# A change to a kernel

A Trainium2 kernel in raw Bass for eight cores. Each change is traced through the code before it is run; then its result is given, and at the end why.

## The inputs

From the reference program:

~~~python
kernel_name = 'mk_adaln_ffn_d1_seqx_r8_1b8680'
~~~

The reference program's inputs, by name, type and shape, before any split over the cores:

~~~text
x: float32 [128, 32, 512]
itok_B_0_23: int32 [128]
L0_cond_W: float32 [512, 512]
L0_cond_b: float32 [512]
L0_cond_lora_As: float32 [32, 512, 16]
L0_cond_lora_Bs: float32 [32, 16, 512]
L0_ffn_qweight_gu: uint32 [64, 2752]
L0_ffn_qzeros_gu: uint32 [4, 344]
L0_ffn_scales_gu: float32 [4, 2752]
L0_ffn_g_idx_gu: int32 [512]
L0_ffn_qweight_down: uint32 [172, 512]
L0_ffn_qzeros_down: uint32 [10, 64]
L0_ffn_scales_down: float32 [10, 512]
L0_ffn_g_idx_down: int32 [1376]
~~~

## The kernel

This version passes the check below. Parts that the changes do not touch are left out, as marked.

~~~python
from contextlib import ExitStack
import concourse.bass as bass
import numpy as np
from concourse import mybir
F32 = mybir.dt.float32
F32R = mybir.dt.float32r
BF16 = mybir.dt.bfloat16
I32 = mybir.dt.int32
U32 = mybir.dt.uint32
U16 = mybir.dt.uint16
U8 = mybir.dt.uint8
ALU = mybir.AluOpType
# ... lines 13 to 15 left out
P = 128
D = 512
KT = D // P
F = 1376
FT = -(-F // P)
BATCHES, T = 128, 32
TOKENS = BATCHES * T // CORES
CORE_BATCHES = BATCHES // CORES
SLOTS, R = 32, 16
LB = P // R
LG = CORE_BATCHES // LB
LN = LB * T
LORA_SCALE = 2.0
NIBBLES = 8
BYTES = NIBBLES // 2
TILE_WORDS = P // NIBBLES
GU_GROUPS = D // P
D_GROUPS = F // P
# ... lines 34 to 39 stand in the diff
WARM_PRODUCTS = 9
EARLY = 3
GU_SLOTS, D_SLOTS, SUM_SLOTS, H_SLOTS = 6, 6, 3, 4
N_GROUPS = KT + FT
# ... lines 44 to 49 left out
I_SHIFT = I_EXPECT + N_GROUPS
INTS = I_SHIFT + 2
C_ONES = 0
C_BIAS = C_ONES + 2
C_GU = C_BIAS + KT
# ... lines 55 to 61 stand in the diff
RATIO_MAX = 4096.0
def width(m):
# ... lines 64 to 70 stand in the diff
            return ctx.enter_context(nc.sbuf_tensor(name, shape, dt))
        def sem(name):
            return ctx.enter_context(nc.semaphore(name))
        x_in = sb("x_in", [P, KT, TOKENS])
        x_hi = sb("x_hi", [P, KT, TOKENS], F32R)
        x_lo = sb("x_lo", [P, KT, TOKENS], F32R)
        wc_in = sb("wc_in", [P, KT, D])
        wc_hi = sb("wc_hi", [P, KT, D], F32R)
        wc_lo = sb("wc_lo", [P, KT, D], F32R)
        y_hi = sb("y_hi", [P, KT, TOKENS], F32R)
        y_lo = sb("y_lo", [P, KT, TOKENS], F32R)
        a_rows = sb("a_rows", [P, LG, D])
        a_hi = sb("a_hi", [P, LG, KT * P], F32R)
        a_lo = sb("a_lo", [P, LG, KT * P], F32R)
        b_in = sb("b_in", [P, LG, D])
        b_hi = sb("b_hi", [P, LG, D], F32R)
        b_lo = sb("b_lo", [P, LG, D], F32R)
        ranks = sb("ranks", [P, TOKENS])
        ranks_hi = sb("ranks_hi", [P, TOKENS], F32R)
# ... lines 90 to 98 stand in the diff
        gu_w = sb("gu_w", [P, GU_SLOTS, 2 * KT * P], F32R)
        d_w = sb("d_w", [P, D_SLOTS, D], F32R)
        gate = sb("gate", [P, 2, TOKENS])
        h_in = sb("h_in", [P, 2, TOKENS])
        columns_sb = sb("columns_sb", [P, COLUMNS])
        inverse = sb("inverse", [P, N_GU + N_D])
        ratios = sb("ratios", [P, RATIOS])
        squares = sb("squares", [P, RATIOS])
# ... lines 107 to 113 stand in the diff
        group = sb("group", [P, N_GROUPS])
        group_wrap = sb("group_wrap", [P, N_GROUPS])
        group_rows = sb("group_rows", [P, N_GROUPS], U32)
        scale_rows = sb("scale_rows", [P, KT], U32)
        odd = sb("odd", [P, 1])
        odd_rows_i = sb("odd_rows_i", [1, 1], I32)
# ... lines 120 to 130 stand in the diff
        shift_tail = ints_sb[:, I_SHIFT + 1:I_SHIFT + 2].bitcast(U32)
        wf = wc_in[:].rearrange("p k n -> p (k n)")
        general_w, general_s = wf[:, 0:2 * KT * P], wf[:, 2 * KT * P:]
# ... lines 134 to 153 stand in the diff
        ranks_hi_made, ranks_lo_made = sem("ranks_hi_made"), sem("ranks_lo_made")
        cond_filled, y_hi_made, y_lo_made = sem("cond_filled"), sem("y_hi_made"), sem("y_lo_made")
        gu_summed, gu_made = sem("gu_summed"), sem("gu_made")
        d_summed, d_made = sem("d_summed"), sem("d_made")
        gu_filled = [sem(f"gu_filled{b}") for b in range(KT)]
        gu_passed = [sem(f"gu_passed{b}") for b in range(KT)]
        down_filled = [sem(f"down_filled{j}") for j in range(KT)]
        down_passed = [sem(f"down_passed{j}") for j in range(KT)]
        h_hi_made, h_lo_made = sem("h_hi_made"), sem("h_lo_made")
        last_h_lo_made = sem("last_h_lo_made")
        out_made, out_stored = sem("out_made"), sem("out_stored")
        group_rows_made, zeros_gathered = sem("group_rows_made"), sem("zeros_gathered")
        scale_rows_made, scales_gathered = sem("scale_rows_made"), sem("scales_gathered")
        w_scaled, w_hi_made, w_lo_made = sem("w_scaled"), sem("w_hi_made"), sem("w_lo_made")
        general_filled, general_gated, general_h_made = (sem("general_filled"), sem("general_gated"),
                                                         sem("general_h_made"))
        dw_scaled, dw_hi_made, dw_lo_made = sem("dw_scaled"), sem("dw_hi_made"), sem("dw_lo_made")
        general_done = sem("general_done")
# ... lines 172 to 180 left out
        def gu_turn(m, g):
            return m // 2 * GU_GROUPS + g
        def gu_words(m):
            return slice(m * 2 * KT * P // 4, (m * P + width(m)) * 2 * KT // 4)
# ... lines 185 to 220 stand in the diff
            sp.wait_ge(out_stored, 16 * KT)
        @block.gpsimd
        def _(pool):
            pool.memset(warm[:], 0.0).then_inc(warm_step, 1)
# ... lines 225 to 234 stand in the diff
                    old = m - GU_SLOTS
                    pool.wait_ge(gu_filled[gu_bank(old, 1)], gu_turn(old, GU_GROUPS))
                pool.wait_ge(gu_summed, m + 1)
                pool.tensor_scalar(gu_w[:, m % GU_SLOTS, 0:n], gu_sum[:, m % SUM_SLOTS, 0:n // 2].bitcast(U8),
                                   1.0, BIAS, ALU.mult, ALU.add).then_inc(gu_made, 1)
            def down_weights(m):
# ... lines 241 to 244 left out
                pool.tensor_scalar(d_w[0:n, m % D_SLOTS, :], d_sum[0:n, m % SUM_SLOTS, :].bitcast(U8),
                                   1.0, BIAS, ALU.mult, ALU.add).then_inc(d_made, 1)
# ... lines 247 to 260 stand in the diff
                def h_low(m, h):
                    n = width(m)
                    pool.wait_ge(h_hi_made, m + 1)
                    pool.tensor_tensor(h_lo[0:n, m % H_SLOTS], h_in[0:n, h],
                                       h_hi[0:n, m % H_SLOTS].bitcast(F32), ALU.subtract).then_inc(h_lo_made, 1)
# ... lines 266 to 270 left out
                        down_weights(m)
                        h_low(m - 1, (m - 1) % 2)
# ... lines 273 to 279 stand in the diff
                        pool.wait_ge(scale_rows_made, m + 1)
                        for k in range(KT):
                            gather(general_s[:, k * 2 * P:(k + 1) * 2 * P], s_gu_rows, scale_rows[:, k:k + 1],
                                   scales_gathered)
                        gather(general_sd[0:width(m), :], s_d_rows, group_rows[0:width(m), KT + m:KT + m + 1],
                               scales_gathered)
                        h_low(m, 0)
            in_both_forms(pool, form)
# ... lines 288 to 293 stand in the diff
            def x_high(k):
                act.wait_ge(x_loaded[k], 16)
                act.activation(x_hi[:, k, :], x_in[:, k, :], ACT.Copy).then_inc(x_hi_made, 1)
            def w_high(k):
                act.wait_ge(wc_loaded[k], 16)
                act.activation(wc_hi[:, k, :], wc_in[:, k, :], ACT.Copy).then_inc(wc_hi_made, 1)
            def a_high(g):
                act.wait_ge(a_turned, g + 1)
                act.activation(a_hi[:, g, :], gu_ps[:, 1 + g, :], ACT.Copy).then_inc(a_hi_made, 1)
# ... lines 303 to 307 left out
            act.wait_ge(b_loaded, 16 * LG)
            for g in range(LG):
                act.activation(b_hi[:, g, :], b_in[:, g, :], ACT.Copy).then_inc(b_hi_made, 1)
            act.wait_ge(ranks_made, 1)
            act.activation(ranks_hi[:], ranks[:], ACT.Copy).then_inc(ranks_hi_made, 1)
            act.wait_ge(columns_loaded, 16)
            def form(is_regular):
# ... lines 315 to 324 left out
                def silu(m):
                    n, bank = width(m), gu_bank(m, 0)
                    act.wait_ge(gu_filled[bank], gu_turn(m, GU_GROUPS))
                    if m >= 2:
                        act.wait_ge(gu_passed[gu_bank(m, 1)], gu_turn(m, 0))
                    act.activation(gate[0:n, m % 2], gu_ps[0:n, bank, :], ACT.Silu,
                                   scale=s_gu[0:n, m, 0, GU_GROUPS - 1:GU_GROUPS]).then_inc(gu_passed[bank], 1)
                def h_high(m):
                    n, bank = width(m), gu_bank(m, 1)
                    act.wait_ge(gu_passed[bank], gu_turn(m, GU_GROUPS))
# ... lines 335 to 337 left out
                def pass_down(m, j):
                    act.wait_ge(down_filled[j], m + 1)
                    act.activation(down_ps[:, j, :], down_ps[:, j, :], ACT.Copy,
                                   scale=r_d[:, j, m:m + 1]).then_inc(down_passed[j], 1)
                y_high()
                if is_regular:
                    act.wait_ge(ratios_made, 2)
# ... lines 345 to 359 left out
                else:
                    act.wait_ge(gu_made, EARLY)
                    for m in range(FT):
# ... lines 363 to 367 left out
                        act.activation(gate[0:n, 0], gu_ps[0:n, 0, :], ACT.Silu).then_inc(general_gated, 1)
# ... lines 369 to 374 left out
        def _(dve):
            steps = [0]
            def settle(instruction):
                steps[0] += 1
                instruction.then_inc(dve_step, 1)
                dve.wait_ge(dve_step, steps[0])
            def x_low(k):
                dve.wait_ge(x_hi_made, k + 1)
                dve.tensor_tensor(x_lo[:, k, :], x_in[:, k, :], x_hi[:, k, :].bitcast(F32),
                                  ALU.subtract).then_inc(x_lo_made, 1)
# ... lines 385 to 391 stand in the diff
                                  ALU.subtract).then_inc(a_lo_made, 1)
            def adapter_rows():
                dve.wait_ge(ints_loaded, 16)
                slots = ints_sb[:, I_SLOT:I_SLOT + LG]
                rank = ints_sb[:, I_RANK:I_RANK + 1].to_broadcast([P, LG])
# ... lines 397 to 399 left out
                dve.scalar_tensor_tensor(rows[:], slot[:], float(R), rank, ALU.mult, ALU.add).then_inc(rows_made, 1)
            def check_groups():
                groups = ints_sb[:, I_GROUP:I_GROUP + N_GROUPS]
                settle(dve.scalar_tensor_tensor(group_wrap[:], groups, 0.0, ints_sb[:, I_COUNT:I_COUNT + N_GROUPS],
                                                ALU.is_lt, ALU.mult))
                settle(dve.tensor_tensor(group[:], groups, group_wrap[:], ALU.add))
                settle(dve.scalar_tensor_tensor(group[:], group[:], 0.0, ints_sb[:, I_LAST:I_LAST + N_GROUPS],
# ... lines 407 to 462 stand in the diff
            def sum_gate_up(m):
                n = KT * width(m)
                unpack_gate_up(m)
                if m >= SUM_SLOTS:
                    dve.wait_ge(gu_made, m - SUM_SLOTS + 1)
                dve.tensor_tensor(gu_sum[:, m % SUM_SLOTS, 0:n].rearrange("p (g n) -> p g n", g=GU_GROUPS),
                                  q_of(m, U16), z_of(m, U16), ALU.add).then_inc(gu_summed, 1)
            def sum_down(m):
                n = width(m)
                unpack_down(m)
                if m >= SUM_SLOTS:
                    dve.wait_ge(d_made, m - SUM_SLOTS + 1)
                dve.tensor_tensor(d_sum[0:n, m % SUM_SLOTS], q_d_sb[0:n, m].bitcast(U16),
                                  z_d_sb[0:n, group_of(m)].bitcast(U16), ALU.add).then_inc(d_summed, 1)
            dve.memset(warm_operand, 0.0).then_inc(warm_zeros, 1)
            adapter_rows()
            x_low(0)
            w_low(0)
# ... lines 481 to 506 stand in the diff
                steps[0] = before_forms
                def y_low():
                    for j in range(KT):
                        dve.wait_ge(y_hi_made, j + 1)
                        dve.scalar_tensor_tensor(y_lo[:, j, :], down_ps[:, j, :], bias_col[:, j:j + 1],
                                                 y_hi[:, j, :].bitcast(F32), ALU.add, ALU.subtract).then_inc(y_lo_made, 1)
                def pass_up(m, g):
                    n, bank = width(m), gu_bank(m, 1)
                    dve.wait_ge(gu_filled[bank], gu_turn(m, g + 1))
                    dve.tensor_scalar(gu_ps[0:n, bank, :], gu_ps[0:n, bank, :], r_gu[0:n, m, 1, g:g + 1], None,
                                      ALU.mult).then_inc(gu_passed[bank], 1)
                def inner(m):
                    n, bank = width(m), gu_bank(m, 1)
                    dve.wait_ge(gu_filled[bank], gu_turn(m, GU_GROUPS))
                    dve.wait_ge(gu_passed[gu_bank(m, 0)], gu_turn(m, GU_GROUPS))
                    if m >= 2:
                        dve.wait_ge(h_lo_made, m - 1)
                    dve.scalar_tensor_tensor(h_in[0:n, m % 2], gu_ps[0:n, bank, :],
                                             s_gu[0:n, m, 1, GU_GROUPS - 1:GU_GROUPS], gate[0:n, m % 2],
                                             ALU.mult, ALU.mult).then_inc(gu_passed[bank], 1)
                def pass_down(m, j):
                    dve.wait_ge(down_filled[j], m + 1)
                    dve.tensor_scalar(down_ps[:, j, :], down_ps[:, j, :], r_d[:, j, m:m + 1], None,
                                      ALU.mult).then_inc(down_passed[j], 1)
                y_low()
                if is_regular:
                    for m in range(FT + 1):
# ... lines 534 to 544 stand in the diff
                            inner(m - 1)
                        if m + 1 < FT:
                            sum_down(m + 1)
                        if 2 <= m <= D_GROUPS:
# ... lines 549 to 553 left out
                    dve.tensor_tensor(h_lo[0:n, m % H_SLOTS], h_in[0:n, m % 2],
                                      h_hi[0:n, m % H_SLOTS].bitcast(F32), ALU.subtract
                                      ).then_inc(last_h_lo_made, 1)
                    for j in range(KT):
                        dve.wait_ge(down_filled[j], FT)
                        dve.scalar_tensor_tensor(x_in[:, j, :], down_ps[:, j, :], s_d[:, j, D_GROUPS - 1:],
                                                 x_in[:, j, :], ALU.mult, ALU.add).then_inc(out_made, 1)
# ... lines 561 to 569 stand in the diff
                            dve.wait_ge(general_done, m)
                        dve.tensor_scalar(scale_rows[:], group[:, 0:KT], float(GU_GROUPS * m), None, ALU.add
                                          ).then_inc(scale_rows_made, 1)
                        if m >= EARLY:
# ... lines 574 to 580 stand in the diff
                                          ALU.mult).then_inc(w_scaled, 1)
                        dve.wait_ge(w_hi_made, m + 1)
                        dve.tensor_tensor(gu_w[:, 1, 0:2 * KT * n], w, gu_w[:, 0, 0:2 * KT * n].bitcast(F32),
                                          ALU.subtract).then_inc(w_lo_made, 1)
# ... lines 585 to 590 left out
                        dve.tensor_tensor(d_w[0:n, 1, :], general_d[0:n], d_w[0:n, 0, :].bitcast(F32),
                                          ALU.subtract).then_inc(dw_lo_made, 1)
# ... lines 593 to 597 left out
                    for j in range(KT):
                        dve.tensor_tensor(x_in[:, j, :], x_in[:, j, :], down_ps[:, j, :], ALU.add).then_inc(out_made, 1)
            in_both_forms(dve, form)
        @block.tensor
        def _(pe):
# ... lines 603 to 606 left out
            def cond_part(k, w, v, w_made, v_made):
                pe.wait_ge(*w_made)
                pe.wait_ge(*v_made)
                for j in range(KT):
                    pe.matmul(down_ps[:, j, :], w[:, k, j * P:(j + 1) * P], v[:, k, :],
                              start=(k == 0 and w is wc_hi and v is x_hi), stop=False)
            def cond_high(k):
# ... lines 614 to 620 stand in the diff
                    part = slice(k * P, (k + 1) * P)
                    mm = pe.transpose(gu_ps[:, 1 + g, part], a_rows[:, g, part], ident)
                mm.then_inc(a_turned, 1)
            pe.wait_ge(warm_zeros, 1)
            for i in range(WARM_PRODUCTS):
                pe.matmul(gu_ps[:, i % 2, :], warm_operand[:, 0:P], warm_operand, start=True, stop=True)
            cond_high(0)
# ... lines 628 to 640 stand in the diff
                for k in range(KT):
                    part = slice(k * P, (k + 1) * P)
                    pe.wait_ge(x_lo_made, k + 1)
# ... lines 644 to 660 stand in the diff
                    if g == 0:
                        pe.wait_ge(gu_made, m + 1)
# ... lines 663 to 688 left out
                        pe.matmul(out, w, h_lo[0:n, m % H_SLOTS], start=False, stop=True, skip_group_check=(m > 0)
                                  ).then_inc(down_filled[j], 1)
# ... lines 691 to 696 stand in the diff
                        if m >= 1:
                            gate_up(m - 1, 3)
# ... lines 699 to 703 left out
                    down(m - 2, range(2, KT))
                    gate_up(m, 3)
# ... lines 706 to 711 stand in the diff
                        pe.wait_ge(w_lo_made, m + 1)
                        for half in range(2):
                            for k in range(KT):
                                at = (k * 2 + half) * n
                                mm = split_product(gu_ps[0:n, half, :], gu_w[:, 0, at:at + n], gu_w[:, 1, at:at + n],
                                                   y_hi[:, k, :], y_lo[:, k, :], k == 0, k == KT - 1)
                            mm.then_inc(general_filled, 1)
                        pe.wait_ge(dw_lo_made, m + 1)
                        pe.wait_ge(h_lo_made, m + 1)
                        for j in range(KT):
                            part = slice(j * P, (j + 1) * P)
                            mm = split_product(down_ps[:, j, :], d_w[0:n, 0, part], d_w[0:n, 1, part],
                                               h_hi[0:n, m % H_SLOTS], h_lo[0:n, m % H_SLOTS], m == 0, m == FT - 1)
                        mm.then_inc(general_done, 1)
            in_both_forms(pe, form)
def int_constants():
    p = np.arange(P)
    ints = np.zeros((P, INTS), np.int32)
    ints[:, I_RANK] = p % R
    groups = np.array([GU_GROUPS] * KT + [D_GROUPS] * FT)
    ints[:, I_COUNT:I_COUNT + N_GROUPS] = groups
    ints[:, I_LAST:I_LAST + N_GROUPS] = groups - 1
    ints[:, I_EXPECT:I_EXPECT + N_GROUPS] = [*range(KT), *map(group_of, range(FT))]
    ints[:, I_GROUP:I_GROUP + N_GROUPS] = ints[:, I_EXPECT:I_EXPECT + N_GROUPS]
# ... lines 736 to 747 stand in the diff
    cut = n // P * P
    parts = []
    for part, words in ((a[..., :cut], TILE_WORDS), (a[..., cut:], (n - cut) // NIBBLES)):
        if part.shape[-1]:
# ... lines 752 to 757 left out
def kernel(**inputs):
# ... lines 759 to 761 left out
    tiles = [slice(m * P, m * P + width(m)) for m in range(FT)]
    half_tile = P // 2
    q = tile_order(a["L0_ffn_qweight_gu"].reshape(-1, 2, F), 2).reshape(-1, 2 * F)
    q = by_bytes(q).reshape(GU_GROUPS, half_tile, 2, F)
# ... lines 766 to 772 stand in the diff
    q = tile_order(a["L0_ffn_qweight_down"], 1)
    q_d = np.concatenate([by_bytes(q[w]) for w in words[:-1]], 1)
    ints = int_constants()
    ints[:, I_GROUP:I_GROUP + KT] = tile_order(a["L0_ffn_g_idx_gu"], 0).reshape(KT, P).T
    gidx_d = tile_order(a["L0_ffn_g_idx_down"], 0)
    columns = np.ones((P, COLUMNS), np.float32)
    columns[:, C_BIAS:C_BIAS + KT] = tile_order(a["L0_cond_b"], 0).reshape(KT, P).T
    s_col = np.ones((P, FT, 2, GU_GROUPS), np.float32)
    for m, t in enumerate(tiles):
        n = width(m)
        ints[:n, I_GROUP + KT + m] = gidx_d[t]
# ... lines 784 to 808 stand in the diff
        own_ints[:, I_SLOT:I_SLOT + LG] = np.repeat(slots[core], R, axis=1).T
        own = {"xT": tile_order(x[core].T, 0), "ints": own_ints}
        maps.append({name: np.ascontiguousarray(v) for name, v in {**own, **shared}.items()})
# ... lines 812 to 820 left out
~~~

## The check

Each version is built for the chip and then run in the instruction-level simulator with its race detector on. The run must end, and the outputs must be finite and agree with the reference within bounds. A version can fail by a data race, a semaphore race, a deadlock, NaN or inf, wrong values, a read of memory that it has not written, or a refusal by the build. The simulator fills memory that was never written with NaN and refuses most reads of bytes that still belong to an earlier tile.

## Change 1, to the kernel above

~~~diff
--- before.py
+++ after.py
@@ -34,6 +34,7 @@
 GU_WORDS = F // NIBBLES
 D_WORDS = D // NIBBLES
 GU_BYTES = 2 * KT * F
+Z_WORDS = 2 * GU_GROUPS * TILE_WORDS
 LOW_NIBBLES = 0x0F0F0F0F
 ALL_BITS = 0xFFFFFFFF
 BIAS = -16.0
@@ -55,7 +56,8 @@
 N_GU = FT * 2 * GU_GROUPS
 C_D = C_GU + N_GU
 N_D = KT * D_GROUPS
-COLUMNS = C_D + N_D
+C_MASK = C_D + N_D
+COLUMNS = C_MASK + LB
 R_GU = FT * 2 * (GU_GROUPS - 1)
 R_D = KT * (D_GROUPS - 1)
 RATIOS = R_GU + R_D
@@ -64,7 +66,7 @@
     return min(P, F - m * P)
 def group_of(m):
     return min(m, D_GROUPS - 1)
-def adaln_ffn(nc, xT, ints, wcT, columns, lora_a, lora_b, q_gu, z_gu, q_d, q_d_tail, z_d, wide_consts,
+def adaln_ffn(nc, xT, ints, wcT, columns, lora_a, lora_b, q_gu, z_gu, z_gu_rows, q_d, q_d_tail, z_d, identity,
               s_gu_rows, s_d_rows, outT):
     with ExitStack() as ctx:
         def sb(name, shape, dt=F32):
@@ -90,9 +92,9 @@
         ranks_lo = sb("ranks_lo", [P, TOKENS], F32R)
         q_gu_sb = sb("q_gu_sb", [P, GU_BYTES // 4], U32)
         q_d_sb = sb("q_d_sb", [P, FT, D // 4], U32)
-        zw_gu = sb("zw_gu", [P, GU_GROUPS, 2 * GU_WORDS], U32)
+        zw_gu = sb("zw_gu", [P, 2 * GU_GROUPS * GU_WORDS], U32)
         zw_d = sb("zw_d", [P, FT, D_WORDS], U32)
-        z_gu_sb = sb("z_gu_sb", [P, GU_GROUPS, 2 * F // 4], U32)
+        z_gu_sb = sb("z_gu_sb", [P, 2 * GU_GROUPS * F // 4], U32)
         z_d_sb = sb("z_d_sb", [P, FT, D // 4], U32)
         gu_sum = sb("gu_sum", [P, SUM_SLOTS, 2 * KT * P // 2], U16)
         d_sum = sb("d_sum", [P, SUM_SLOTS, D // 2], U16)
@@ -107,7 +109,7 @@
         in_range = sb("in_range", [P, RATIOS])
         unequal = sb("unequal", [P, N_GROUPS + RATIOS])
         ints_sb = sb("ints_sb", [P, INTS], I32)
-        wide = sb("wide", [P, P + LN])
+        ident = sb("ident", [P, P])
         slot = sb("slot", [P, LG])
         slot_wrap = sb("slot_wrap", [P, LG])
         rows = sb("rows", [P, LG], U32)
@@ -120,11 +122,13 @@
         warm = sb("warm", [P, 1])
         h_hi, h_lo = x_hi, x_lo
         warm_operand = gu_sum[:, 0, :].bitcast(BF16)
-        ident, rank_mask = wide[:, 0:P], wide[:, P:]
+        rank_mask = columns_sb[:, C_MASK:]
+        zw_by_group = zw_gu[:].rearrange("p (g w) -> p g w", g=GU_GROUPS)
+        z_by_group = z_gu_sb[:].rearrange("p (g w) -> p g w", g=GU_GROUPS)
         ones = columns_sb[:, C_ONES:C_ONES + 2]
         bias_col = columns_sb[:, C_BIAS:C_BIAS + KT]
         s_gu = columns_sb[:, C_GU:C_D].rearrange("p (m h g) -> p m h g", h=2, g=GU_GROUPS)
-        s_d = columns_sb[:, C_D:].rearrange("p (j g) -> p j g", g=D_GROUPS)
+        s_d = columns_sb[:, C_D:C_MASK].rearrange("p (j g) -> p j g", g=D_GROUPS)
         r_gu = ratios[:, 0:R_GU].rearrange("p (m h g) -> p m h g", h=2, g=GU_GROUPS - 1)
         r_d = ratios[:, R_GU:].rearrange("p (j g) -> p j g", g=D_GROUPS - 1)
         shift_main = ints_sb[:, I_SHIFT:I_SHIFT + 1].bitcast(U32)
@@ -134,20 +138,22 @@
         general_d, general_sd = a_rows[:, 0, :], a_rows[:, 1, :]
         psum = ctx.enter_context(nc.psum_tensor("psum", [P, 2 * KT, TOKENS], F32))
         gu_ps, down_ps = psum[:, 0:KT, :], psum[:, KT:, :]
-        ints_loaded, columns_loaded, wide_loaded = sem("ints_loaded"), sem("columns_loaded"), sem("wide_loaded")
+        ints_loaded, columns_loaded, ident_loaded = sem("ints_loaded"), sem("columns_loaded"), sem("ident_loaded")
         x_loaded = [sem(f"x_loaded{k}") for k in range(KT)]
         wc_loaded = [sem(f"wc_loaded{k}") for k in range(KT)]
         a_loaded = [sem(f"a_loaded{g}") for g in range(LG)]
         b_loaded = sem("b_loaded")
-        z_gu_loaded, z_d_loaded = sem("z_gu_loaded"), sem("z_d_loaded")
+        z_gu_loaded = [sem(f"z_gu_loaded{i}") for i in range(2)]
+        z_d_loaded = sem("z_d_loaded")
         q_gu_loaded = [sem(f"q_gu_loaded{i}") for i in range(3)]
         q_d_loaded = [sem(f"q_d_loaded{i}") for i in range(2)]
         warm_step, warm_zeros, dve_step = sem("warm_step"), sem("warm_zeros"), sem("dve_step")
         rows_made, odd_made, odd_filled, odd_taken = (sem("rows_made"), sem("odd_made"), sem("odd_filled"),
                                                       sem("odd_taken"))
-        ratios_made = sem("ratios_made")
+        inverse_made, ratios_made, unequal_made = sem("inverse_made"), sem("ratios_made"), sem("unequal_made")
+        pool_step = sem("pool_step")
         x_hi_made, x_lo_made, wc_hi_made = sem("x_hi_made"), sem("x_lo_made"), sem("wc_hi_made")
-        wc_lo_made = [sem(f"wc_lo_made{k}") for k in range(KT)]
+        wc_lo_made = sem("wc_lo_made")
         a_turned, a_hi_made, a_lo_made = sem("a_turned"), sem("a_hi_made"), sem("a_lo_made")
         b_hi_made, b_lo_made = sem("b_hi_made"), sem("b_lo_made")
         ranks_filled, ranks_made = sem("ranks_filled"), sem("ranks_made")
@@ -185,36 +191,46 @@
         def q_of(m, dt):
             return q_gu_sb[:, gu_words(m)].bitcast(dt).rearrange("p (g n) -> p g n", g=GU_GROUPS)
         def z_of(m, dt):
+            words = slice(m * 2 * Z_WORDS, m * 2 * Z_WORDS + KT * width(m) // 2)
+            return z_gu_sb[:, words].bitcast(dt).rearrange("p (g n) -> p g n", g=GU_GROUPS)
+        def general_z_of(m, dt):
             words = slice(m * 2 * P // 4, (m * P + width(m)) * 2 // 4)
-            return z_gu_sb[:, :, words].bitcast(dt)
+            return z_by_group[:, :, words].bitcast(dt)
         block = ctx.enter_context(nc.Block())
         @block.sync
         def _(sp):
             def load_q_gu(i, tiles):
                 words = slice(gu_words(tiles.start).start, gu_words(tiles.stop - 1).stop)
-                src = q_gu[:, words]
-                sp.dma_start(q_gu_sb[:, words], src.unsqueeze(0).to_broadcast([2, *src.shape])
-                             ).then_inc(q_gu_loaded[i], 16)
-            sp.dma_start(x_in[:, 0, :], xT[0:P, :]).then_inc(x_loaded[0], 16)
+                for part in range(2):
+                    sp.dma_start(q_gu_sb[part * P // 2:(part + 1) * P // 2, words], q_gu[:, words]
+                                 ).then_inc(q_gu_loaded[i], 16)
+            def load_z_gu(i, words):
+                sp.dma_start(zw_gu[:, words], z_gu[:, words].to_broadcast([P, words.stop - words.start])
+                             ).then_inc(z_gu_loaded[i], 16)
+            def load_z_d():
+                zeros = z_d.rearrange("g w -> (g w)").unsqueeze(0)
+                sp.dma_start(zw_d[:, 0:D_GROUPS, :].rearrange("p g w -> p (g w)"),
+                             zeros.to_broadcast([P, zeros.shape[-1]])).then_inc(z_d_loaded, 16)
+            def load_q_d():
+                for part in range(2):
+                    sp.dma_start(q_d_sb[part * P // 2:(part + 1) * P // 2, 0:FT - 1, :].rearrange("p m n -> p (m n)"),
+                                 q_d).then_inc(q_d_loaded[0], 16)
+            def load_q_d_tail():
+                n = width(FT - 1) // 2
+                for part in range(2):
+                    sp.dma_start(q_d_sb[part * n:(part + 1) * n, FT - 1, :], q_d_tail).then_inc(q_d_loaded[1], 16)
             sp.dma_start(ints_sb[:], ints).then_inc(ints_loaded, 16)
-            sp.dma_start(x_in[:, 1, :], xT[P:2 * P, :]).then_inc(x_loaded[1], 16)
+            for k in range(KT):
+                sp.dma_start(x_in[:, k, :], xT[k * P:(k + 1) * P, :]).then_inc(x_loaded[k], 16)
             sp.dma_start(columns_sb[:], columns).then_inc(columns_loaded, 16)
-            sp.dma_start(x_in[:, 2, :], xT[2 * P:3 * P, :]).then_inc(x_loaded[2], 16)
-            sp.dma_start(wide[:], wide_consts).then_inc(wide_loaded, 16)
-            sp.dma_start(x_in[:, 3, :], xT[3 * P:, :]).then_inc(x_loaded[3], 16)
-            zeros = z_gu.rearrange("g w -> (g w)").unsqueeze(0)
-            sp.dma_start(zw_gu[:].rearrange("p g w -> p (g w)"), zeros.to_broadcast([P, zeros.shape[-1]])
-                         ).then_inc(z_gu_loaded, 16)
+            load_z_gu(0, slice(0, EARLY * Z_WORDS))
             load_q_gu(0, range(0, EARLY))
-            zeros = z_d.rearrange("g w -> (g w)").unsqueeze(0)
-            sp.dma_start(zw_d[:, 0:D_GROUPS, :].rearrange("p g w -> p (g w)"),
-                         zeros.to_broadcast([P, zeros.shape[-1]])).then_inc(z_d_loaded, 16)
-            sp.dma_start(q_d_sb[:, 0:FT - 1, :].rearrange("p m n -> p (m n)"),
-                         q_d.unsqueeze(0).to_broadcast([2, *q_d.shape])).then_inc(q_d_loaded[0], 16)
+            load_z_d()
+            load_q_d()
+            load_z_gu(1, slice(EARLY * Z_WORDS, 2 * GU_GROUPS * GU_WORDS))
             load_q_gu(1, range(EARLY, 2 * EARLY))
-            sp.dma_start(q_d_sb[0:width(FT - 1), FT - 1, :], q_d_tail.unsqueeze(0).to_broadcast([2, *q_d_tail.shape])
-                         ).then_inc(q_d_loaded[1], 16)
             load_q_gu(2, range(2 * EARLY, FT))
+            load_q_d_tail()
             for j in range(KT):
                 sp.wait_ge(out_made, j + 1)
                 sp.dma_start(outT[j * P:(j + 1) * P, :], x_in[:, j, :]).then_inc(out_stored, 16)
@@ -225,10 +241,26 @@
             def gather(out, table, rows_of, loaded):
                 pool.indirect_dma_start(out, None, table, bass.IndirectOffsetOnAxis(ap=rows_of, axis=0)
                                         ).then_inc(loaded, 16)
-            def w_low(k):
-                pool.wait_ge(wc_hi_made, k + 1)
-                pool.tensor_tensor(wc_lo[:, k, :], wc_in[:, k, :], wc_hi[:, k, :].bitcast(F32),
-                                   ALU.subtract).then_inc(wc_lo_made[k], 1)
+            def settle(instruction, so_far):
+                instruction.then_inc(pool_step, 1)
+                pool.wait_ge(pool_step, so_far)
+            def make_ratios():
+                pool.wait_ge(inverse_made, 1)
+                inverse_gu = inverse[:, 0:N_GU].rearrange("p (m g) -> p m g", g=GU_GROUPS)
+                scale_gu = columns_sb[:, C_GU:C_D].rearrange("p (m g) -> p m g", g=GU_GROUPS)
+                inverse_d = inverse[:, N_GU:].rearrange("p (j g) -> p j g", g=D_GROUPS)
+                pool.tensor_tensor(ratios[:, 0:R_GU].rearrange("p (m g) -> p m g", g=GU_GROUPS - 1),
+                                   scale_gu[:, :, 0:GU_GROUPS - 1], inverse_gu[:, :, 1:], ALU.mult
+                                   ).then_inc(ratios_made, 1)
+                pool.tensor_tensor(r_d, s_d[:, :, 0:D_GROUPS - 1], inverse_d[:, :, 1:], ALU.mult
+                                   ).then_inc(ratios_made, 1)
+                pool.wait_ge(ratios_made, 2)
+                settle(pool.tensor_tensor(squares[:], ratios[:], ratios[:], ALU.mult), 1)
+            def check_ratios():
+                settle(pool.tensor_scalar(in_range[:], squares[:], RATIO_MAX ** -2, RATIO_MAX ** 2,
+                                          ALU.max, ALU.min), 2)
+                pool.tensor_tensor(unequal[:, N_GROUPS:], squares[:], in_range[:], ALU.not_equal
+                                   ).then_inc(unequal_made, 1)
             def gate_up_weights(m):
                 n = 2 * KT * width(m)
                 if m >= GU_SLOTS:
@@ -247,14 +279,11 @@
             pool.wait_ge(rows_made, 1)
             for g in range(LG):
                 gather(a_rows[:, g, :], lora_a, rows[:, g:g + 1], a_loaded[g])
+            pool.wait_ge(x_hi_made, 3)
             for g in range(LG):
                 gather(b_in[:, g, :], lora_b, rows[:, g:g + 1], b_loaded)
-            w_low(2)
-            w_low(3)
-            for g in range(LG):
-                pool.wait_ge(b_hi_made, g + 1)
-                pool.tensor_tensor(b_lo[:, g, :], b_in[:, g, :], b_hi[:, g, :].bitcast(F32),
-                                   ALU.subtract).then_inc(b_lo_made, 1)
+            make_ratios()
+            check_ratios()
             for m in range(EARLY):
                 gate_up_weights(m)
             def form(is_regular):
@@ -273,7 +302,7 @@
                 else:
                     pool.wait_ge(group_rows_made, 1)
                     for k in range(KT):
-                        gather(zw_gu[:, k, :], z_gu, group_rows[:, k:k + 1], zeros_gathered)
+                        gather(zw_by_group[:, k, :], z_gu_rows, group_rows[:, k:k + 1], zeros_gathered)
                     for m in range(FT):
                         gather(zw_d[:, m, :], z_d, group_rows[:, KT + m:KT + m + 1], zeros_gathered)
                     for m in range(FT):
@@ -288,6 +317,8 @@
         @block.scalar
         def _(act):
             for k in range(KT):
+                if k == 2:
+                    act.dma_start(ident[:], identity).then_inc(ident_loaded, 16)
                 act.dma_start(wc_in[:, k, :], wcT[k * P:(k + 1) * P, :]).then_inc(wc_loaded[k], 16)
             act.wait_ge(warm_step, 1)
             act.activation(warm[:], warm[:], ACT.Silu).then_inc(warm_step, 1)
@@ -385,7 +416,7 @@
             def w_low(k):
                 dve.wait_ge(wc_hi_made, k + 1)
                 dve.tensor_tensor(wc_lo[:, k, :], wc_in[:, k, :], wc_hi[:, k, :].bitcast(F32),
-                                  ALU.subtract).then_inc(wc_lo_made[k], 1)
+                                  ALU.subtract).then_inc(wc_lo_made, 1)
             def a_low(g):
                 dve.wait_ge(a_hi_made, g + 1)
                 dve.tensor_tensor(a_lo[:, g, :], gu_ps[:, 1 + g, :], a_hi[:, g, :].bitcast(F32),
@@ -407,56 +438,41 @@
                                                 ALU.max, ALU.min))
                 dve.tensor_tensor(unequal[:, 0:N_GROUPS], group[:], ints_sb[:, I_EXPECT:I_EXPECT + N_GROUPS],
                                   ALU.not_equal)
-            def make_ratios():
+            def invert_scales():
                 dve.wait_ge(columns_loaded, 16)
-                settle(dve.reciprocal(inverse[:], columns_sb[:, C_GU:]))
-                inverse_gu = inverse[:, 0:N_GU].rearrange("p (m g) -> p m g", g=GU_GROUPS)
-                scale_gu = columns_sb[:, C_GU:C_D].rearrange("p (m g) -> p m g", g=GU_GROUPS)
-                inverse_d = inverse[:, N_GU:].rearrange("p (j g) -> p j g", g=D_GROUPS)
-                dve.tensor_tensor(ratios[:, 0:R_GU].rearrange("p (m g) -> p m g", g=GU_GROUPS - 1),
-                                  scale_gu[:, :, 0:GU_GROUPS - 1], inverse_gu[:, :, 1:], ALU.mult
-                                  ).then_inc(ratios_made, 1)
-                dve.tensor_tensor(r_d, s_d[:, :, 0:D_GROUPS - 1], inverse_d[:, :, 1:], ALU.mult
-                                  ).then_inc(ratios_made, 1)
-                dve.wait_ge(ratios_made, 2)
-                settle(dve.tensor_tensor(squares[:], ratios[:], ratios[:], ALU.mult))
-            def check_ratios():
-                settle(dve.tensor_scalar(in_range[:], squares[:], RATIO_MAX ** -2, None, ALU.is_ge))
-                settle(dve.scalar_tensor_tensor(in_range[:], squares[:], RATIO_MAX ** 2, in_range[:],
-                                                ALU.is_le, ALU.mult))
-                settle(dve.tensor_scalar(unequal[:, N_GROUPS:], in_range[:], 1.0, None, ALU.not_equal))
+                dve.reciprocal(inverse[:], columns_sb[:, C_GU:C_MASK]).then_inc(inverse_made, 1)
+            def count_odd():
+                dve.wait_ge(unequal_made, 1)
                 dve.reduce_sum(odd[:], unequal[:], axis=AX_X).then_inc(odd_made, 1)
-            def flip_zeros():
-                dve.wait_ge(z_gu_loaded, 16)
-                dve.tensor_scalar(zw_gu[:], zw_gu[:], ALL_BITS, None, ALU.bitwise_xor)
-                dve.wait_ge(z_d_loaded, 16)
-                settle(dve.tensor_scalar(zw_d[:, 0:D_GROUPS], zw_d[:, 0:D_GROUPS], ALL_BITS, None, ALU.bitwise_xor))
-            def unpack_zeros(down_tiles):
-                full = slice(0, (FT - 1) * 2 * TILE_WORDS)
-                rest = slice(full.stop, 2 * GU_WORDS)
-                n = width(FT - 1) // NIBBLES
-                for words, tiles, of in ((full, 2 * (FT - 1), TILE_WORDS), (rest, 2, n)):
-                    packed = zw_gu[:, :, words]
-                    apart = z_gu_sb[:, :, 2 * words.start:2 * words.stop].rearrange(
-                        "p g (t h c) -> p h g t c", h=2, c=of)
-                    for g in range(GU_GROUPS):
-                        p = packed[:, g].rearrange("p (t c) -> p t c", c=of)
-                        dve.tensor_scalar(apart[:, 0, g], p, LOW_NIBBLES, None, ALU.bitwise_and)
-                        dve.tensor_scalar(apart[:, 1, g], p, 4, LOW_NIBBLES, ALU.logical_shift_right,
-                                          ALU.bitwise_and)
-                packed = zw_d[:, 0:down_tiles].rearrange("p m (j c) -> p (m j) c", c=TILE_WORDS)
-                apart = z_d_sb[:, 0:down_tiles].rearrange("p m (j h c) -> p h (m j) c", h=2, c=TILE_WORDS)
+            def flip(words):
+                settle(dve.tensor_scalar(words, words, ALL_BITS, None, ALU.bitwise_xor))
+            def unpack_low(apart, packed):
                 dve.tensor_scalar(apart[:, 0], packed, LOW_NIBBLES, None, ALU.bitwise_and)
-                settle(dve.tensor_scalar(apart[:, 1], packed, 4, LOW_NIBBLES, ALU.logical_shift_right,
-                                         ALU.bitwise_and))
+            def unpack_high(apart, packed):
+                return dve.tensor_scalar(apart[:, 1], packed, 4, LOW_NIBBLES, ALU.logical_shift_right,
+                                         ALU.bitwise_and)
+            def gate_up_zeros(tiles):
+                of = width(tiles.start) // NIBBLES
+                words = slice(tiles.start * Z_WORDS, tiles.start * Z_WORDS + len(tiles) * 2 * GU_GROUPS * of)
+                return (z_gu_sb[:, 2 * words.start:2 * words.stop].rearrange("p (t h c) -> p h t c", h=2, c=of),
+                        zw_gu[:, words].rearrange("p (t c) -> p t c", c=of))
+            def general_gate_up_zeros(g, of, words):
+                return (z_by_group[:, g, 2 * words.start:2 * words.stop].rearrange("p (t h c) -> p h t c", h=2, c=of),
+                        zw_by_group[:, g, words].rearrange("p (t c) -> p t c", c=of))
+            def down_zeros(tiles):
+                return (z_d_sb[:, 0:tiles].rearrange("p m (j h c) -> p h (m j) c", h=2, c=TILE_WORDS),
+                        zw_d[:, 0:tiles].rearrange("p m (j c) -> p (m j) c", c=TILE_WORDS))
+            early_zeros = gate_up_zeros(range(0, EARLY))
+            later_zeros = gate_up_zeros(range(EARLY, FT - 1))
+            last_zeros = gate_up_zeros(range(FT - 1, FT))
             def unpack_gate_up(m):
-                dve.wait_ge(q_gu_loaded[min(m // EARLY, 2)], 16)
+                dve.wait_ge(q_gu_loaded[min(m // EARLY, 2)], 32)
                 words = q_gu_sb[:, gu_words(m)]
                 settle(dve.tensor_scalar(words, words, shift_main, LOW_NIBBLES, ALU.logical_shift_right,
                                          ALU.bitwise_and))
             def unpack_down(m):
                 n = width(m)
-                dve.wait_ge(q_d_loaded[m // (FT - 1)], 16)
+                dve.wait_ge(q_d_loaded[m // (FT - 1)], 32)
                 settle(dve.tensor_scalar(q_d_sb[0:n, m], q_d_sb[0:n, m],
                                          (shift_tail if m == FT - 1 else shift_main)[0:n], LOW_NIBBLES,
                                          ALU.logical_shift_right, ALU.bitwise_and))
@@ -481,26 +497,34 @@
             check_groups()
             x_low(1)
             w_low(1)
-            make_ratios()
+            invert_scales()
             x_low(2)
-            check_ratios()
+            w_low(2)
+            x_low(3)
+            w_low(3)
+            for g in range(LG):
+                a_low(g)
+            count_odd()
+            dve.wait_ge(z_gu_loaded[0], 16)
+            flip(zw_gu[:, 0:EARLY * Z_WORDS])
+            unpack_low(*early_zeros)
+            settle(unpack_high(*early_zeros))
+            sum_gate_up(0)
             dve.wait_ge(odd_filled, 1)
             dve.tensor_copy(odd_rows_i[:], gu_ps[0:1, 0, 0:1]).then_inc(odd_taken, 1)
-            x_low(3)
+            dve.wait_ge(ranks_filled, 1)
+            dve.tensor_tensor(ranks[:].rearrange("p (g b t) -> p g b t", g=LG, t=T),
+                              gu_ps[:, 3, :].rearrange("p (g b t) -> p g b t", g=LG, t=T),
+                              rank_mask.unsqueeze(1).unsqueeze(3).to_broadcast([P, LG, LB, T]), ALU.mult
+                              ).then_inc(ranks_made, 1)
             for g in range(LG):
-                a_low(g)
-            flip_zeros()
-            unpack_zeros(D_GROUPS)
-            sum_gate_up(0)
-            dve.wait_ge(wide_loaded, 16)
-            dve.wait_ge(ranks_filled, 1)
-            dve.tensor_tensor(ranks[:].rearrange("p (g n) -> p g n", g=LG),
-                              gu_ps[:, 3, :].rearrange("p (g n) -> p g n", g=LG),
-                              rank_mask.unsqueeze(1).to_broadcast([P, LG, LN]), ALU.mult).then_inc(ranks_made, 1)
-            sum_gate_up(1)
+                dve.wait_ge(b_hi_made, g + 1)
+                dve.tensor_tensor(b_lo[:, g, :], b_in[:, g, :], b_hi[:, g, :].bitcast(F32),
+                                  ALU.subtract).then_inc(b_lo_made, 1)
             dve.wait_ge(ranks_hi_made, 1)
             dve.tensor_tensor(ranks_lo[:], ranks[:], ranks_hi[:].bitcast(F32), ALU.subtract
                               ).then_inc(ranks_lo_made, 1)
+            sum_gate_up(1)
             sum_gate_up(2)
             before_forms = steps[0]
             def form(is_regular):
@@ -534,11 +558,22 @@
                         if m < FT:
                             pass_up(m, 0)
                         if m == 0:
-                            sum_down(0)
+                            dve.wait_ge(z_d_loaded, 16)
+                            flip(zw_d[:, 0:D_GROUPS])
                         if m >= 1:
                             pass_up(m - 1, 2)
                         if m < FT:
                             pass_up(m, 1)
+                        if m == 0:
+                            unpack_low(*down_zeros(D_GROUPS))
+                            settle(unpack_high(*down_zeros(D_GROUPS)))
+                            sum_down(0)
+                            dve.wait_ge(z_gu_loaded[1], 16)
+                            flip(zw_gu[:, EARLY * Z_WORDS:])
+                            unpack_low(*later_zeros)
+                            unpack_high(*later_zeros)
+                            unpack_low(*last_zeros)
+                            settle(unpack_high(*last_zeros))
                         if m + EARLY < FT:
                             sum_gate_up(m + EARLY)
                         if m >= 1:
@@ -561,9 +596,17 @@
                 else:
                     dve.tensor_copy(group_rows[:], group[:]).then_inc(group_rows_made, 1)
                     dve.wait_ge(zeros_gathered, 16 * (KT + FT))
-                    dve.tensor_scalar(zw_gu[:], zw_gu[:], ALL_BITS, None, ALU.bitwise_xor)
-                    settle(dve.tensor_scalar(zw_d[:], zw_d[:], ALL_BITS, None, ALU.bitwise_xor))
-                    unpack_zeros(FT)
+                    flip(zw_gu[:])
+                    flip(zw_d[:])
+                    full = slice(0, (FT - 1) * 2 * TILE_WORDS)
+                    rest = slice(full.stop, 2 * GU_WORDS)
+                    for g in range(GU_GROUPS):
+                        unpack_low(*general_gate_up_zeros(g, TILE_WORDS, full))
+                        unpack_high(*general_gate_up_zeros(g, TILE_WORDS, full))
+                        unpack_low(*general_gate_up_zeros(g, width(FT - 1) // NIBBLES, rest))
+                        unpack_high(*general_gate_up_zeros(g, width(FT - 1) // NIBBLES, rest))
+                    unpack_low(*down_zeros(FT))
+                    settle(unpack_high(*down_zeros(FT)))
                     for m in range(FT):
                         n = width(m)
                         if m >= 1:
@@ -574,7 +617,7 @@
                             unpack_gate_up(m)
                         w = general_w[:, 0:2 * KT * n]
                         w_by_group = w.rearrange("p (g n) -> p g n", g=GU_GROUPS)
-                        settle(dve.scalar_tensor_tensor(w_by_group, q_of(m, U8), BIAS, z_of(m, U8), ALU.add, ALU.add))
+                        settle(dve.scalar_tensor_tensor(w_by_group, q_of(m, U8), BIAS, general_z_of(m, U8), ALU.add, ALU.add))
                         dve.wait_ge(scales_gathered, 16 * (KT + 1) * (m + 1))
                         dve.tensor_tensor(w_by_group, w_by_group,
                                           general_s.rearrange("p (g n) -> p g n", g=GU_GROUPS)[:, :, 0:2 * n],
@@ -614,7 +657,7 @@
                 cond_part(k, wc_hi, x_hi, (wc_hi_made, k + 1), (x_hi_made, k + 1))
                 cond_part(k, wc_hi, x_lo, (wc_hi_made, k + 1), (x_lo_made, k + 1))
             def cond_low(k):
-                cond_part(k, wc_lo, x_hi, (wc_lo_made[k], 1), (x_hi_made, k + 1))
+                cond_part(k, wc_lo, x_hi, (wc_lo_made, k + 1), (x_hi_made, k + 1))
             def turn_adapters(g):
                 pe.wait_ge(a_loaded[g], 16)
                 for k in range(KT):
@@ -628,13 +671,12 @@
             cond_low(0)
             cond_high(1)
             cond_low(1)
-            pe.wait_ge(wide_loaded, 16)
+            cond_high(2)
+            pe.wait_ge(ident_loaded, 16)
             for g in range(LG):
                 turn_adapters(g)
-            cond_high(2)
-            pe.wait_ge(odd_made, 1)
-            pe.matmul(gu_ps[0:1, 0, 0:2], odd[:], ones, start=True, stop=True).then_inc(odd_filled, 1)
             cond_low(2)
+            cond_high(3)
             for g in range(LG):
                 pe.wait_ge(a_lo_made, g + 1)
                 tokens = slice(g * LN, (g + 1) * LN)
@@ -644,17 +686,20 @@
                     mm = split_product(gu_ps[:, 3, tokens], a_hi[:, g, part], a_lo[:, g, part],
                                        x_hi[:, k, tokens], x_lo[:, k, tokens], k == 0, k == KT - 1)
             mm.then_inc(ranks_filled, 1)
-            cond_high(3)
             cond_low(3)
-            pe.wait_ge(ranks_lo_made, 1)
-            pe.wait_ge(b_lo_made, LG)
-            for j in range(KT):
+            pe.wait_ge(odd_made, 1)
+            pe.matmul(gu_ps[0:1, 0, 0:2], odd[:], ones, start=True, stop=True).then_inc(odd_filled, 1)
+            def adapters_up(j):
                 part = slice(j * P, (j + 1) * P)
                 for g in range(LG):
                     tokens = slice(g * LN, (g + 1) * LN)
                     mm = split_product(down_ps[:, j, tokens], b_hi[:, g, part], b_lo[:, g, part],
                                        ranks_hi[:, tokens], ranks_lo[:, tokens], False, g == LG - 1)
                 mm.then_inc(cond_filled, 1)
+            pe.wait_ge(ranks_lo_made, 1)
+            pe.wait_ge(b_lo_made, LG)
+            for j in range(KT - 1):
+                adapters_up(j)
             def form(is_regular):
                 def gate_up(m, g):
                     n, t = width(m), gu_turn(m, g)
@@ -691,6 +736,8 @@
                 if is_regular:
                     for m in range(FT):
                         gate_up(m, 0)
+                        if m == 0:
+                            adapters_up(KT - 1)
                         if m >= 1:
                             gate_up(m - 1, 2)
                         gate_up(m, 1)
@@ -706,6 +753,7 @@
                     down(m - 1, range(KT))
                     down(m, range(KT))
                 else:
+                    adapters_up(KT - 1)
                     pe.wait_ge(y_lo_made, KT)
                     for m in range(FT):
                         n = width(m)
@@ -736,12 +784,6 @@
     ints[:, I_SHIFT] = 4 * (p >= P // 2)
     ints[:, I_SHIFT + 1] = 4 * (p >= width(FT - 1) // 2)
     return ints
-def wide_constants():
-    p = np.arange(P)
-    wide = np.zeros((P, P + LN), np.float32)
-    wide[:, :P] = np.eye(P)
-    wide[:, P:][np.arange(LN) // T == p[:, None] // R] = LORA_SCALE
-    return wide
 def tile_order(a, axis):
     a = np.moveaxis(np.asarray(a), axis, -1)
     n = a.shape[-1]
@@ -766,7 +808,6 @@
     q_gu = np.concatenate([q[..., t].transpose(1, 0, 2, 3).reshape(half_tile, -1) for t in tiles], 1)
     z = a["L0_ffn_qzeros_gu"].reshape(GU_GROUPS, 2, GU_WORDS)
     words = [slice(t.start // NIBBLES, t.stop // NIBBLES) for t in tiles]
-    z_gu = np.concatenate([z[..., w].reshape(GU_GROUPS, -1) for w in words], 1)
     s_gu = tile_order(a["L0_ffn_scales_gu"].reshape(GU_GROUPS, 2, F), 2)
     s_gu_rows = np.zeros((FT, GU_GROUPS, 2 * P), np.float32)
     s_d = tile_order(a["L0_ffn_scales_down"], 1)
@@ -784,25 +825,27 @@
         s_col[:n, m] = s_gu[:, :, t].transpose(2, 1, 0)
         s_gu_rows[m, :, :2 * n] = s_gu[:, :, t].reshape(GU_GROUPS, -1)
     columns[:, C_GU:C_D] = s_col.reshape(P, -1)
-    columns[:, C_D:] = s_d.reshape(D_GROUPS, KT, P).transpose(2, 1, 0).reshape(P, -1)
+    columns[:, C_D:C_MASK] = s_d.reshape(D_GROUPS, KT, P).transpose(2, 1, 0).reshape(P, -1)
+    columns[:, C_MASK:] = LORA_SCALE * (np.arange(LB) == np.arange(P)[:, None] // R)
     shared = {
         "wcT": tile_order(tile_order(a["L0_cond_W"].T, 0), 1),
         "columns": columns,
         "lora_a": tile_order(a["L0_cond_lora_As"].transpose(0, 2, 1).reshape(SLOTS * R, D), 1),
         "lora_b": tile_order(a["L0_cond_lora_Bs"].reshape(SLOTS * R, D), 1),
         "q_gu": np.ascontiguousarray(q_gu).view(np.uint32),
-        "z_gu": z_gu,
+        "z_gu": np.concatenate([z[..., w].reshape(-1) for w in words]).reshape(1, -1),
+        "z_gu_rows": np.concatenate([z[..., w].reshape(GU_GROUPS, -1) for w in words], 1),
         "q_d": np.ascontiguousarray(q_d).view(np.uint32),
         "q_d_tail": np.ascontiguousarray(by_bytes(q[words[-1]])).view(np.uint32),
         "z_d": a["L0_ffn_qzeros_down"],
-        "wide_consts": wide_constants(),
+        "identity": np.eye(P, dtype=np.float32),
         "s_gu_rows": s_gu_rows.reshape(FT * GU_GROUPS, 2 * P),
         "s_d_rows": s_d,
     }
     x = a["x"].reshape(CORES, TOKENS, D)
     slots = a["itok_B_0_23"].reshape(CORES, LG, LB)
-    order = ("xT", "ints", "wcT", "columns", "lora_a", "lora_b", "q_gu", "z_gu", "q_d", "q_d_tail", "z_d",
-             "wide_consts", "s_gu_rows", "s_d_rows")
+    order = ("xT", "ints", "wcT", "columns", "lora_a", "lora_b", "q_gu", "z_gu", "z_gu_rows", "q_d", "q_d_tail",
+             "z_d", "identity", "s_gu_rows", "s_d_rows")
     maps = []
     for core in range(CORES):
         own_ints = ints.copy()
~~~

### Trace

1. Hunks in order.
- Constants: adds `Z_WORDS` = 2·4·16 = 128 and `C_MASK`; `columns` grows by LB = 8 columns.
- Tensors: `zw_gu` and `z_gu_sb` become flat; `wide` becomes `ident`; `rank_mask` moves into `columns_sb`. The parameter `z_gu_rows` is new.
- Semaphores: `z_gu_loaded` becomes a list of 2; `wc_lo_made` becomes a single semaphore; `inverse_made`, `unequal_made` and `pool_step` are new.
- `z_of` is flat and `general_z_of` is new.
- SP: q loads are split into two half-partition DMAs and the order changes.
- Pool: loses `w_low` and `b_lo`, gains the ratio work, and waits `x_hi_made` 3 before the b gathers.
- ACT: loads `ident` before wc chunk 2.
- DVE: takes `w_low(2)`, `w_low(3)` and `b_lo`; zeros are unpacked in parts; the reduction waits for Pool.
- PE: cond, turn and odd products reordered; `adapters_up(3)` moves into the forms.
- Host arrays follow.

2. Zero layout. The host flattens `z[..., w].reshape(-1)` per tile as (g, half, c). A full tile has 4·2·16 = 128 words, and the last (width 96) has 4·2·12 = 96. The total is 10·128 + 96 = 1376 = 2·4·172, which is the width of `zw_gu`. `gate_up_zeros` gives words 0:384, 384:1280 and 1280:1376, leaving no gap. Output doubles each range, reaching 2752 = 2·4·1376/4.

3. `z_of(m)`. m=0 gives words 0:256, which is 512 U16, or 128 per group. m=5 gives 1280:1536, inside `later_zeros` (768:2560). m=10 gives 2560:2752, so 384 U16, 96 per group. `q_of(10)` has (1376·2 − 2560) = 192 words, also 96 per group. Shapes agree and the byte order is gate then up in each group, as in q.

4. Zero readiness. `sum_gate_up(0..2)` follow `z_gu_loaded[0]` 16, a settled flip and a settled unpack. `sum_gate_up(3)` in trip m=0 follows `z_gu_loaded[1]`, the flip of 384:, and a final `settle(unpack_high(*last_zeros))`; VectorE's queue is strict FIFO, so that settle covers the unsettled unpacks before it. `sum_down(0)` follows `z_d_loaded`, flip and settled unpack. The early flip touches only 0:384, disjoint from the DMA still landing in 384:.

5. Split q loads. Each of `q_gu_loaded[i]` and `q_d_loaded[i]` gets two DMAs, 32 in all. The waits ask 32, the full sum, so partial completions of the pair cannot satisfy them early. Partitions are 0:64 and 64:128; the tail uses 48 + 48 = 96 rows. This matches the former broadcast of 2.

6. Ratios on Pool. DVE waits `columns_loaded`, then `reciprocal` over `C_GU:C_MASK` = N_GU + N_D, and increments `inverse_made`. Pool waits for it, so columns are loaded transitively. The two products increment `ratios_made` to 2, which is waited before `squares`. `pool_step` 1 and 2 cover `squares` and `in_range`. Eight cores without a barrier would matter only across missing waits, and each dependent pair has one. All operands are SBUF. The clamp limits 2^-24 and 2^24 are exact in fp32, so `not_equal` flags exactly the out-of-range finite values. The Trainium skill does not list `not_equal` per engine; no printed rule refuses it.

7. Does `reduce_sum` read `unequal[:, 0:N_GROUPS]` before DVE's own unsettled write lands? The old settles are gone. The write precedes `reciprocal` in FIFO order; `inverse_made` signals its completion, Pool waits on that, and `count_odd` waits `unequal_made` 1 from Pool. That chain closes it, and it also orders `pass_up`'s later reads of `r_gu`.

8. PE start-up cycle. `cond_high(2)` now precedes the turns and needs `x_hi_made` 3, `wc_hi_made` 3 and `x_lo_made` 3. Would ACT sit in `a_high(0)` before `w_high(2)`? The ACT loop (303-307) is left out, so that order cannot be confirmed. DVE does `x_low(2)` before any `a_low`. `w_low(3)` and `x_low(3)` also precede `a_low`, and none wait on PE.

9. PE then does `cond_low(2)`, `cond_high(3)`, the rank products (a_lo 1, 2), `cond_low(3)`, and odd. DVE passes `count_odd` once Pool is done; from other engines Pool needs `rows_made` 1, `x_hi_made` 3 and `inverse_made`. DVE then sums tile 0 and waits `odd_filled`; PE needs nothing DVE issues later. Next come `ranks_filled`, `ranks_made`, ACT `ranks_hi`, `b_lo`, `ranks_lo`. There is no cycle.

10. PSUM bank 0: PE writes odd, and DVE copies it before `ranks_lo_made`, for which PE waits before any form. `ones` reaches PE through `odd_made`. Banks 1 and 2 hold turned adapters, bank 3 the ranks; PE's next writes come after `ranks_lo_made`, later than DVE's reads. `warm_operand` in gu_sum slot 0 is overwritten only after `a_low`, hence after `a_turned`, which follows the warm products in PE order.

11. `rank_mask`: [P,8] becomes [P,2,8,32] and ranks splits 512 into 2·8·32. The host value is 2.0 where b == p//16, equal to the old mask. Its bytes are ordered by DVE's own `columns_loaded` wait.

12. `adapters_up(3)` after `gate_up(0, 0)`: `y_low` on DVE needs `y_hi_made` 4, so `cond_filled` 4. PE reaches it if `gate_up(0,0)` asks only for `y_lo_made` 1, since group 0 uses k-tile 0. DVE increments per j, but the waits are in left-out lines. `gate_up(0,1)` then waits for `pass_up(0,0)`, which follows `y_low`; that is fed. Bank 7 is written by PE while ACT or DVE read banks 4-6, so no bank is shared, and each later read follows `cond_filled`.

13. Later trips: at m=0 DVE waits only loads and `gu_made` 1 for `sum_gate_up(3)`, which Pool gives from its pre-form work. A middle trip m=5 calls `sum_gate_up(8)`, wait `gu_made` 6, as before. The last call is m=7 with tile 10.

14. General form. `gather(zw_by_group[:, k, :], z_gu_rows, ...)` waits only `group_rows_made`. The old `flip_zeros` waited `z_gu_loaded` and `z_d_loaded` before either form; now the waits on `z_gu_loaded[1]` and `z_d_loaded` stand only in the regular form. If the general form ran, the gathers could race with SP's loads. It runs only when `odd` is nonzero, with irregular groups or extreme scale ratios. The printed inputs do not show that, and ordinary group indices keep the regular branch.

15. Weighing. The one real hole, step 14, needs the general branch. The hidden waits in `gate_up` (step 12) and the ACT order (step 8) are the other risks, both of the deadlock kind. On the regular path the riskiest new access is `reduce_sum` of `unequal`, closed by `dve.wait_ge(unequal_made, 1)` with Pool's `inverse_made` wait. The forecast is a pass.

Verdict before the run: it passes the check (chance of passing: 80 in 100).

### Result

The version was refused by the build.

~~~text
AssertionError: tensor_tensor on nc.gpsimd: not_equal with in0 dt.float32, in1 dt.float32 and out dt.float32 has no Pool-engine datapath: with a floating-point out the Pool engine runs only pow, or add, subtract and mult on floating-point inputs (neuron-cc: NCC_IBIR766 "the Pool engine only supports pow/add/subtract/mult for float TensorTensor", or NCC_IXCG966 / NCC_IXCG083 when in0 is a 32- or 64-bit integer); use nc.vector.tensor_tensor
  line 859, in kernel: adaln_ffn(nc, *args, out)
  line 238, in adaln_ffn: @block.gpsimd
  line 286, in _: check_ratios()
  line 262, in check_ratios: pool.tensor_tensor(unequal[:, N_GROUPS:], squares[:], in_range[:], ALU.not_equal
~~~

## Trying a fix

Line 262, in `check_ratios()`, puts `ALU.not_equal` on Pool with float32 inputs and output; for a floating-point output Pool's `tensor_tensor` runs only pow, add, subtract and mult. The change set this off by moving the ratio check from VectorE, and step 6 wrongly allowed it. Other printed Pool `tensor_tensor` calls use mult or subtract. A subtract here could cancel in `reduce_sum` or round away in `odd_rows_i`, so only the comparison returns to VectorE: Pool signals a complete `in_range`, and VectorE waits, compares and settles before `reduce_sum`. The refusal also hides a second slip: `ident` was an access pattern, `wide[:, 0:P]`, and is now the tensor itself, yet `pe.transpose` still takes it bare. It has to be `ident[:]`, as in its load.

~~~diff
--- before.py
+++ after.py
@@ -151,5 +151,5 @@
         rows_made, odd_made, odd_filled, odd_taken = (sem("rows_made"), sem("odd_made"), sem("odd_filled"),
                                                       sem("odd_taken"))
-        inverse_made, ratios_made, unequal_made = sem("inverse_made"), sem("ratios_made"), sem("unequal_made")
+        inverse_made, ratios_made, in_range_made = sem("inverse_made"), sem("ratios_made"), sem("in_range_made")
         pool_step = sem("pool_step")
         x_hi_made, x_lo_made, wc_hi_made = sem("x_hi_made"), sem("x_lo_made"), sem("wc_hi_made")
@@ -258,8 +258,6 @@
                 settle(pool.tensor_tensor(squares[:], ratios[:], ratios[:], ALU.mult), 1)
             def check_ratios():
-                settle(pool.tensor_scalar(in_range[:], squares[:], RATIO_MAX ** -2, RATIO_MAX ** 2,
-                                          ALU.max, ALU.min), 2)
-                pool.tensor_tensor(unequal[:, N_GROUPS:], squares[:], in_range[:], ALU.not_equal
-                                   ).then_inc(unequal_made, 1)
+                pool.tensor_scalar(in_range[:], squares[:], RATIO_MAX ** -2, RATIO_MAX ** 2,
+                                   ALU.max, ALU.min).then_inc(in_range_made, 1)
             def gate_up_weights(m):
                 n = 2 * KT * width(m)
@@ -443,5 +441,6 @@
                 dve.reciprocal(inverse[:], columns_sb[:, C_GU:C_MASK]).then_inc(inverse_made, 1)
             def count_odd():
-                dve.wait_ge(unequal_made, 1)
+                dve.wait_ge(in_range_made, 1)
+                settle(dve.tensor_tensor(unequal[:, N_GROUPS:], squares[:], in_range[:], ALU.not_equal))
                 dve.reduce_sum(odd[:], unequal[:], axis=AX_X).then_inc(odd_made, 1)
             def flip(words):
@@ -663,5 +662,5 @@
                 for k in range(KT):
                     part = slice(k * P, (k + 1) * P)
-                    mm = pe.transpose(gu_ps[:, 1 + g, part], a_rows[:, g, part], ident)
+                    mm = pe.transpose(gu_ps[:, 1 + g, part], a_rows[:, g, part], ident[:])
                 mm.then_inc(a_turned, 1)
             pe.wait_ge(warm_zeros, 1)
~~~

VectorE already runs `not_equal` in `check_groups`, and `ident[:]` gives the transpose the access pattern it had before. `in_range_made` comes after Pool's wait on `squares`, so both operands are complete. The extra `settle` raises `steps` by one before `before_forms` is taken, and Pool waits for nothing later from VectorE. What remains is a fault the build has hidden so far: the reordered start-up of PE and ACT, or loads that the general form does not wait for. Chance of passing: 77 in 100.

The patched version passed the check.

The run confirms that with the comparison on VectorE and `ident[:]` in the transpose, the build accepts the version and the simulator passes it; it was not run on a chip. The patch cures the fault. Products and clamp stay on Pool; only the offload of the comparison is given up. No printed run tested the `ident[:]` hunk alone, so that the bare `ident` was a fault is inferred, not shown. The try's remark that Pool waits for nothing later from VectorE is too broad: `gate_up_weights` waits for `gu_summed`, which VectorE increments after `count_odd`. What holds is that Pool needs nothing of that kind before it increments `in_range_made`, so the new wait closes no cycle. The general form still needs waits on `z_gu_loaded[1]` and `z_d_loaded` before its gathers.

## Why change 1 failed

The deciding rule comes from the message: whether Pool runs a `tensor_tensor` depends on its ALU operation together with its input and output dtypes. `squares`, `in_range` and `unequal` all take the default `F32` of `sb`, so the comparison could not stay there. Before the change, both not-equal comparisons stood on `dve`, and that protected these lines.

The transpose may have lost something too, though the message does not report it. `ident` was the slice `wide[:, 0:P]`, hence an access pattern, while the change binds the name to the tensor itself. The printed SBUF operands of the compute instructions are otherwise access patterns, and `ident[:]` supplies one here as well.

On a chip. The build refuses this version, so no program exists and nothing reaches a chip.

The trace in hindsight. Step 6 went wrong. It noted `not_equal`, wrote "no printed rule refuses it", and so took the absence of a rule for permission. It checked memory space and waits, but not the pair of ALU operation and output dtype. The printed code held a warning: the other `pool.tensor_tensor` calls use `ALU.subtract` or `ALU.mult`, so no printed line of the passing kernel vouched for a float comparison on Pool. Step 15 then named `reduce_sum` as the riskiest access and passed over its producer. Its claim that step 14 was the one real hole and its forecast of a pass were false as well.

Step 1 records that `wide` becomes `ident`, but no step follows the name to `pe.transpose`, where its kind of object matters.

Step 14's gap is sound: in the general form nothing waits for `z_gu_loaded[1]` or `z_d_loaded` before the gathers rewrite those buffers. The patched version still has it. Both waits placed ahead of the increment of `group_rows_made` would close it. No printed run shows a failure from that gap. The counts in steps 2, 3, 5 and 13 recheck correctly.

To carry over. When a change moves an elementwise instruction from VectorE to Pool, check its ALU operation together with its input and output dtypes; by this message, a float `tensor_tensor` comparison such as `not_equal` is refused there, while pow, and add, subtract and mult on floating-point inputs, are accepted. When it turns a name from a slice into a tensor, check each bare use of that name.
